# A change to a kernel

A Trainium2 kernel in raw Bass. Each change is traced through the code before it is run; then its result is given, and at the end why.

## The inputs

From the reference program:

~~~python
kernel_name = 'mk_decoder_postln_d1_seqx_r4_ef8fb2'
~~~

The reference program's inputs, by name, type and shape:

~~~text
x: float32 [16, 256, 256]
ctx_1024: float32 [16, 77, 256]
L0_attn_in_w: float32 [512, 256]
L0_attn_in_b: float32 [512]
L0_attn_conv_w: float32 [512, 1, 4]
L0_attn_conv_b: float32 [512]
L0_attn_xp_w: float32 [32, 512]
L0_attn_xp_b: float32 [32]
L0_attn_out_w: float32 [256, 16]
L0_attn_out_b: float32 [256]
L0_xattn_gamma_media: float32 [256]
L0_xattn_beta_media: float32 [256]
L0_xattn_gamma_lat: float32 [256]
L0_xattn_beta_lat: float32 [256]
L0_xattn_Wq: float32 [256, 1024]
L0_xattn_bq: float32 [1024]
L0_xattn_Wkv: float32 [256, 2048]
L0_xattn_bkv: float32 [2048]
L0_xattn_Wo: float32 [1024, 256]
L0_xattn_bo: float32 [256]
L0_ffn_expert_embeddings: float32 [8, 256]
L0_ffn_first_linear: float32 [8, 512, 256]
L0_ffn_second_linear: float32 [8, 256, 512]
~~~

## The kernel

This version passes the check below. Parts that the changes do not touch are left out, as marked.

~~~python
from contextlib import ExitStack
import numpy as np
import concourse.bass as bass
from concourse import mybir
F32 = mybir.dt.float32
F32R = mybir.dt.float32r
U32 = mybir.dt.uint32
ALU = mybir.AluOpType
ACT = mybir.ActivationFunctionType
AX = mybir.AxisListType
P = 128
B, S, D = 16, 256, 256
# ... lines 13 to 16 left out
E, I = 8, 512
NTOK = B * S
CAP = NTOK // E
EPS = 1e-5
# ... lines 21 to 34 left out
ST = CAP // P
QSCALE = float(DH) ** -0.5
S0, T0, AVB, WOB, G0, NG = 0, 2, 3, 4, 5, 3
V_INB, V_CW, V_CB, V_BQ, V_BK, V_BV = 0, 4, 20, 24, 32, 40
V_GM, V_BM, V_GL, V_BL, V_N = 48, 50, 52, 54, 56
# ... lines 40 to 51 left out
OP = [u[0] for u in FLAT].index("op")
XP = [u[0] for u in FLAT].index("xp")
def need(eng, sem, value):
    if isinstance(value, int) and value <= 0:
        return
    eng.wait_ge(sem, value)
def at(b, value):
    return isinstance(b, int) and b == value
def build(nc, x, xT, ctxt, in_w, xp_w, out_w, vecs, vec16, Wq, Wkv, Wo, bo, emb, W1, W2, out):
    slots = nc.dram_tensor("slots", (TRASH + 4 * P, ROW), F32).ap()
    cxd_hi = nc.dram_tensor("cxd_hi", (P, KD, CT * P), F32).ap()
    cxd_lo = nc.dram_tensor("cxd_lo", (P, KD, CT * P), F32).ap()
    vcd_hi = nc.dram_tensor("vcd_hi", (CT * P, INNER), F32).ap()
    vcd_lo = nc.dram_tensor("vcd_lo", (CT * P, INNER), F32).ap()
    top = ExitStack()
    with top:
        def sb(name, shape, dt=F32, where=top):
            return where.enter_context(nc.sbuf_tensor(name, shape, dt))
        def sem(name):
            return top.enter_context(nc.semaphore(name))
        ps = top.enter_context(nc.psum_tensor("ps", [P, 8, 512], F32))
        ident = sb("ident", [P, P])
        powm = sb("powm", [P, 4])
        warm = sb("warm", [P, 4])
        rawbuf = ExitStack()
        raw = sb("raw", [P, 2, 1024], F32, rawbuf)
        rawbuf.close()
        inw_hi = sb("inw_hi", [P, KD, DI], F32R)
        inw_lo = sb("inw_lo", [P, KD, DI], F32R)
        MIXER = (("hp", [P, NC, S + TAPS - 1]),
                 ("cv", [P, NC, S]),
                 ("th", [P, NC, S]),
                 ("inw", [P, KD, DI]), ("xts", [P, KD, S]), ("xs", [P, NT, D]))
        mixer = ExitStack()
        hp, cv, th, inw, xts, xs = [sb(name, shape, F32, mixer) for name, shape in MIXER]
        mixer.close()
        w1_hi0 = sb("w1_hi0", [P, KD * I], F32R)
        w1_lo0 = sb("w1_lo0", [P, KD * I], F32R)
        w2_hi0 = sb("w2_hi0", [P, I // P * D], F32R)
        w2_lo0 = sb("w2_lo0", [P, I // P * D], F32R)
        xsl0 = sb("xsl0", [P, ST, ROW])
        assert sum(int(np.prod(shape[1:])) for _, shape in MIXER) <= 2 * KD * I + 2 * I // P * D + ST * ROW
        one = ExitStack()
        def s1(name, shape, dt=F32):
            return sb(name, shape, dt, one)
        w_hi = s1("w_hi", [P, 4, 2048], F32R)
        w_lo = s1("w_lo", [P, 4, 2048], F32R)
        xpr = s1("xpr", [P, NC, 2 * NST])
# ... lines 100 to 113 left out
        initr = sb("initr", [P, ST, ROW], F32, clear)
        clear.close()
        lastrow = ExitStack()
        xrow_b = sb("xrow_b", [P, NT, ROW], F32, lastrow)
# ... lines 118 to 125 left out
        staging = sb("staging", [P, 6, 1024], F32, stage)
# ... lines 127 to 195 left out
        def s2(name, shape, dt=F32):
            return sb(name, shape, dt, two)
        wraw = s2("wraw", [P, E - 1, 2, 1024])
        w1_hi = [w1_hi0, s2("w1_hi1", [P, KD * I], F32R)]
        w1_lo = [w1_lo0, s2("w1_lo1", [P, KD * I], F32R)]
        w2_hi = [w2_hi0, s2("w2_hi1", [P, I // P * D], F32R)]
        w2_lo = [w2_lo0, s2("w2_lo1", [P, I // P * D], F32R)]
        w1r, w2r = raw[:, 0, :], raw[:, 1, :]
        def weights_in(e):
            return (w1r, w2r) if e == 0 else (wraw[:, e - 1, 0, :], wraw[:, e - 1, 1, :])
        xsl = [xsl0, s2("xsl1", [P, ST, ROW])]
        xs_hi = s2("xs_hi", [P, KD, CAP], F32R)
        xs_lo = s2("xs_lo", [P, KD, CAP], F32R)
        h_hi = s2("h_hi", [P, I // P, CAP], F32R)
        h_lo = s2("h_lo", [P, I // P, CAP], F32R)
        yo = [s2(f"yo{i}", [P, ST, D]) for i in range(2)]
        wm = s2("wm", [P, ST])
        wsl = s2("wsl", [P, E, ST])
        tku = s2("tku", [P, E, ST, 2], U32)
        blk = ExitStack()
        s2b = lambda name, shape: sb(name, shape, F32R, blk)
        sb("before_blk", [P, 2 * KD * S + 4 * I // P * S - 2048], F32, blk)
        bx_hi, bx_lo = s2b("bx_hi", [P, KD, S]), s2b("bx_lo", [P, KD, S])
        bh_hi, bh_lo = s2b("bh_hi", [P, I // P, S]), s2b("bh_lo", [P, I // P, S])
        blk.close()
        bs = [s2(f"bs{i}", [P, ST, ROW]) for i in range(2)]
        fo = [s2(f"fo{i}", [P, ST, D]) for i in range(2)]
        lo = s2("lo", [P, NT, D])
        s2("after_lo", [P, 4 * KD * S + 6 * I // P * S - 2048 - 2 * ST * ROW - 2 * ST * D - NT * D])
        f_st = s2("f_st", [P, E, ST, 6])
        f_mv = s2("f_mv", [P, E, ST, 2])
        f_vv = s2("f_vv", [P, E, ST])
        f_sd = s2("f_sd", [P, E, ST])
        f_r0 = s2("f_r0", [P, E, ST])
        f_cr = s2("f_cr", [P, E, ST])
        f_rs = s2("f_rs", [P, E, ST])
        f_nm = s2("f_nm", [P, E, ST])
        l_st = s2("l_st", [P, NT, 6])
        l_mv = s2("l_mv", [P, NT, 2])
        l_vv = s2("l_vv", [P, NT])
        l_rs = s2("l_rs", [P, NT])
        own_w = s2("own_w", [P, NT, 2])
        wd = s2("wd", [P, NT])
        two.close()
        vec_ld, inw_ld, xpr_ld, small_ld = sem("vec_ld"), sem("inw_ld"), sem("xpr_ld"), sem("small_ld")
        xT_ld, xT1_ld, x_ld, ctx_ld = sem("xT_ld"), sem("xT1_ld"), sem("x_ld"), sem("ctx_ld")
        part_ld = [sem(f"part_ld{i}") for i in range(8)]
        const_set, initr_set, init_st, zero_set = sem("const_set"), sem("initr_set"), sem("init_st"), sem("zero_set")
        w_hi_set, w_lo_set, xpw_set = sem("w_hi_set"), sem("w_lo_set"), sem("xpw_set")
        wk_lo_set, bvb_set, cvec_mm, cvec_set = sem("wk_lo_set"), sem("bvb_set"), sem("cvec_mm"), sem("cvec_set")
        bq_set = sem("bq_set")
        oww_ld, owx_set, ysh_set, ysl_set = sem("oww_ld"), sem("owx_set"), sem("ysh_set"), sem("ysl_set")
        s_mm, nmx_set, exp_set, rinv_set, norm_set, twice_set, pad_set = (
            sem("s_mm"), sem("nmx_set"), sem("exp_set"), sem("rinv_set"), sem("norm_set"), sem("twice_set"), sem("pad_set"))
        t_mm, pTh_set, pTl_set, av_mm, oTh_set, oTl_set, wo_mm = (
            sem("t_mm"), sem("pTh_set"), sem("pTl_set"), sem("av_mm"), sem("oTh_set"), sem("oTl_set"), sem("wo_mm"))
# ... lines 252 to 274 left out
        route_step, tot_set, cum_mm, seen_set, prod_set, rank_set, slot_set, sc_done = (
            sem("route_step"), sem("tot_set"), sem("cum_mm"), sem("seen_set"), sem("prod_set"), sem("rank_set"),
            sem("slot_set"), sem("sc_done"))
# ... lines 278 to 280 left out
        wh_set, wl_set = sem("wh_set"), sem("wl_set")
# ... lines 282 to 285 left out
        fstat_set, fsd_set, fnm_set, fo_set = sem("fstat_set"), sem("fsd_set"), sem("fnm_set"), sem("fo_set")
# ... lines 287 to 332 left out
        pZ_hi, pZ_lo = [part[:, 0:KT * S].rearrange("p (j s) -> p j s", j=KT) for part in (vst_hi, vst_lo)]
# ... lines 334 to 360 left out
        def _(sp):
# ... lines 362 to 368 left out
            def expert_weights(e):
                for part, w in enumerate((W1, W2)):
                    sp.dma_start(wraw[:, e - 1, part, :], w[e]).then_inc(ew_ld[e - 1], 16)
# ... lines 372 to 374 left out
            def keep_context(c):
                need(sp, cxl_set, c + 1)
                need(sp, cx_st, 32 * c)
                for d, part in zip(cx_tiles, (cx_hi, cx_lo)):
                    sp.dma_start(d[bass.ds(c, 1)].rearrange("o p k t -> (o p) k t"), ap(part[:])).then_inc(cx_st, 16)
            def keep_values(c):
                need(sp, vcl_set, 2 * c + 2)
                need(sp, vc_st, 32 * c)
                for d, part in zip(vc_tiles, (vst_hi, vst_lo)):
                    sp.dma_start(d[bass.ds(c, 1)].rearrange("o p n -> (o p) n"), ap(part[:])).then_inc(vc_st, 16)
# ... lines 385 to 391 left out
            def first():
# ... lines 393 to 411 left out
                for d, part in zip(cx_rows, (kv_hi[0], kv_lo[0])):
                    sp.dma_start(ap(part[:, :, S:KEYS]), d[0]).then_inc(kvc_ld, 16)
# ... lines 414 to 427 left out
            def body(b, par, have, had, tile):
# ... lines 429 to 446 left out
                if "nxt" in have:
                    need(sp, cx_st, 32 * tile + 32)
                    need(sp, k_mm, 8 * b)
                    for d, part in zip(cx_rows, (kv_hi[1 - par], kv_lo[1 - par])):
                        sp.dma_start(ap(part[:, :, S:KEYS]), d[bass.ds(a, 1)].rearrange("o p k t -> (o p) k t")
# ... lines 452 to 474 left out
            sp.wait_ge(sc_done, 64 * (B - 1))
# ... lines 476 to 482 left out
            sp.wait_ge(sc_done, 64 * B)
# ... lines 484 to 509 left out
            sp.wait_ge(sc_done, 64 * B + 64 * E)
        @block.tensor
        def _(pe):
# ... lines 513 to 700 left out
                unit("vc", 0, 1, 0, ps[:, 2, :])
                pe.wait_ge(hp_set, 2)
                pe.wait_ge(zero_set, 1)
                pe.wait_ge(wk_lo_set, 1)
                pe.wait_ge(w_lo_set, 3)
                unit("k", 0, 0, 0, ps[:, 7, :])
                pe.wait_ge(xa_set, 1)
                pe.wait_ge(w_lo_set, 5)
                unit("q", 0, 0, 0, ps[:, 5, :])
                pe.wait_ge(vcl_set, 2)
                unit("vc", 1, 1, 0, ps[:, 4, :])
                pe.wait_ge(kl_set, 1)
                unit("v", 0, 0, 0, ps[:, 7, :])
                pe.wait_ge(hp_set, 4)
            first()
            def rows(e, u, loaded):
                need(pe, xsl_ld[u], loaded)
                need(pe, xtl_set, 2 * stage(e))
                for k in range(KD):
                    for s in range(ST):
                        last = pe.transpose(ps[:, k, s * P:(s + 1) * P], xsl[u][:, s, k * P:(k + 1) * P], ident[:])
                    last.then_inc(xt_mm, 1)
            def inner(e, u, tiles=range(I // P)):
                need(pe, xtl_set, 2 * stage(e) + 2)
                need(pe, wl_set, 2 * e + 2)
                for i in tiles:
                    need(pe, hl_set, 4 * stage(e) - 3 + i)
                    for k in range(KD):
                        c = slice(k * I + i * P, k * I + (i + 1) * P)
                        last = three(ps[:, 2 + i, :], w1_hi[u][:, c], w1_lo[u][:, c], xs_hi[:, k, :], xs_lo[:, k, :],
                                     k == 0, k == KD - 1)
                    last.then_inc(h_mm, 1)
            def outer(e, u, pairs=range(ST // 2)):
                for pair in pairs:
                    need(pe, yo_set, 4 * e - 2 + 2 * pair)
                    for i in range(I // P):
                        if pair == 0:
                            need(pe, hl_set, 4 * stage(e) + i + 1)
                        for half in range(2):
                            s = 2 * pair + half
                            c = slice(i * D, (i + 1) * D)
                            last = three(ps[:, 6 + pair, half * D:(half + 1) * D], h_hi[:, i, s * P:(s + 1) * P],
                                         h_lo[:, i, s * P:(s + 1) * P], w2_hi[u][:, c], w2_lo[u][:, c],
                                         i == 0 and half == 0, i == I // P - 1)
                    last.then_inc(o_mm, 1)
            def block_inner(i):
                pe.wait_ge(xtl_set, 2)
                for k in range(KD):
                    c = slice(k * I + i * P, k * I + (i + 1) * P)
                    last = three(ps[:, B_MID[i], 0:S], w1_hi[0][:, c], w1_lo[0][:, c],
                                 bx_hi[:, k, :], bx_lo[:, k, :], k == 0, k == KD - 1)
                last.then_inc(h_mm, 1)
            def block_outer():
                pe.wait_ge(prod_set, B)
                for i in range(I // P):
                    pe.wait_ge(hl_set, i + 1)
                    for t in range(NT):
# ... lines 758 to 876 left out
            def last_inner(half, tiles):
                e, u = E - 1, 1
                need(pe, xtl_set, 2 * stage(e) + 2)
                need(pe, wl_set, 2 * e + 2)
# ... lines 881 to 909 left out
        def _(act):
            IDN = ACT.Identity
            def unit(name, idx, bb, par, g):
                if name == "k":
# ... lines 914 to 916 left out
                    act.activation(k_hi[:, idx % 2, :], g[:, 0:KCOL], IDN,
                                   bias=vec[:, V_BK + idx:V_BK + idx + 1]).then_inc(kh_set, 1)
                if name == "q":
# ... lines 920 to 922 left out
                    for c in range(2):
                        h = 2 * idx + c
                        last = act.activation(q_hi[:, idx % 2, c * S:(c + 1) * S], g[:, c * S:(c + 1) * S], IDN,
                                              bias=vec[:, V_BQ + h:V_BQ + h + 1])
# ... lines 927 to 932 left out
                if name == "in":
                    need(act, in_mm, 2 * bb + idx + 1)
                    need(act, cv_set, 4 * bb - 2 + 2 * idx)
                    for c in range(2):
                        ct = 2 * idx + c
                        last = act.activation(hp[:, ct, TAPS - 1:], g[:, c * S:(c + 1) * S], IDN,
                                              bias=vec[:, V_INB + ct:V_INB + ct + 1])
                    last.then_inc(hp_set, 1)
                if name == "xp":
                    need(act, xp_mm, bb + 1)
                    act.activation(ut[:], g[32:32 + NST, 0:S], IDN, bias=v16[:, 1:2], scale=0.5).then_inc(ut_set, 1)
                    need(act, ut_set, bb + 1)
                    act.activation(th2[:], ut[:], ACT.Tanh, scale=0.5).then_inc(th2_set, 1)
                    act.activation(e1[:], g[0:NST, 0:S], ACT.Exp, bias=v16[:, 0:1], scale=0.5).then_inc(e1_set, 1)
                    need(act, e1_set, bb + 1)
                    need(act, ys_set, bb)
                    act.activation(dec[:], e1[:], ACT.Exp, scale=-1.0).then_inc(dec_set, 1)
# ... lines 950 to 953 left out
                if name == "cT":
                    need(act, ctx_mm, bb + 1)
                    need(act, cxl_set, bb)
                    for k in range(KD):
                        last = act.activation(cfull[:, k, :], g[:, k * P:(k + 1) * P], IDN,
                                              bias=vec[:, V_BM + k:V_BM + k + 1], scale=vec[:, V_GM + k:V_GM + k + 1])
                    last.then_inc(cxf_set, 1)
                if name == "ln":
                    need(act, ln_mm, bb + 1)
                    need(act, kvl_set, 2 * bb)
                    for k in range(KD):
                        act.activation(full[:, k, 0:S], g[:, k * S:(k + 1) * S], IDN,
                                       bias=vec[:, V_BL + k:V_BL + k + 1],
                                       scale=vec[:, V_GL + k:V_GL + k + 1]).then_inc(lnf_set, 1)
# ... lines 968 to 976 left out
            def first_tap(bb, idx):
                need(act, hp_set, 2 * bb + idx + 1)
                need(act, h2_set, 2 * bb + idx - 1)
                for c in range(2):
                    ct = 2 * idx + c
                    act.activation(cv[:, ct, :], hp[:, ct, 0:S], IDN, bias=vec[:, V_CB + ct:V_CB + ct + 1],
                                   scale=vec[:, V_CW + 4 * ct:V_CW + 4 * ct + 1]).then_inc(tap_set[ct], 1)
# ... lines 984 to 987 left out
            def part1(e, u):
                if e:
                    act.wait_ge(ew_ld[e - 1], PART + 32)
                else:
                    act.wait_ge(w1r_ld, 16)
                if e > 1:
                    act.wait_ge(h_mm, 4 * stage(e) - 4)
                act.activation(w1_hi[u][:], weights_in(e)[0], ACT.Copy).then_inc(wh_set, 1)
            def part2(e, u):
                if e == 0:
                    act.wait_ge(w2r_ld, 16)
                if e > 1:
                    act.wait_ge(o_mm, 2 * e - 2)
                act.activation(w2_hi[u][:], weights_in(e)[1], ACT.Copy).then_inc(wh_set, 1)
            def parts(e, u):
                part1(e, u)
                part2(e, u)
            def tanh_half(b, u):
# ... lines 1006 to 1008 left out
                act.activation(th[:, 2 * u:2 * u + 2, :], cv[:, 2 * u:2 * u + 2, :], ACT.Tanh,
                               scale=0.5).then_inc(th_set, 1)
            def split_hi(chunks):
                for c in chunks:
                    _, which, half = CHUNKS[c]
                    act.wait_ge(part_ld[c], 16)
                    act.activation(w_hi[:, which, 1024 * half:1024 * (half + 1)], staged(c),
                                   ACT.Copy, scale=1.0 if which else QSCALE).then_inc(w_hi_set, 1)
# ... lines 1017 to 1055 left out
            def xparts(e):
                for k in range(KD):
                    need(act, xt_mm, 2 * e + k + 1)
                    need(act, h_mm, 4 * stage(e))
                    act.activation(xs_hi[:, k, :], ps[:, k, :], ACT.Copy).then_inc(xth_set, 1)
            def body(b, par, have, had, tile):
                for h in range(H):
# ... lines 1063 to 1070 left out
                    if here:
                        need(act, nmx_set, n + 1)
                        need(act, t_mm, 2 * n - 2)
                        for t in range(NT):
                            act.activation(prob[:, h % 2, t, 0:KEYS], ps[:, S0 + t, 0:KEYS], ACT.Exp,
                                           bias=nmx[:, h % 2, t:t + 1],
# ... lines 1077 to 1107 left out
                    if at(b, B - 1) and h == 0:
                        act.wait_ge(xp_mm, B)
                        part1(0, 0)
                    if at(b, B - 1) and h == 1:
                        act.wait_ge(xa_set, B)
                        part2(0, 0)
            bodies(act, body)
            def ending():
# ... lines 1116 to 1122 left out
                act.wait_ge(av_mm, n - 1)
                act.wait_ge(wo_mm, n - 3)
                act.activation(oT_hi[:, 0, :], ps[:, AVB, 0:S], ACT.Copy).then_inc(oTh_set, 1)
                act.wait_ge(av_mm, n)
                act.activation(oT_hi[:, 1, :], ps[:, G0 + 1, 0:S], ACT.Copy).then_inc(oTh_set, 1)
                unit("x2T", 0, B - 1, 0, ps[:, G0, :])
                act.wait_ge(x2T_set, B)
                act.activation(bx_hi[:], x2T[:], ACT.Copy).then_inc(xth_set, 2)
                second_weight(B - 1)
                block_relu()
                xparts(0)
                act.activation(warm[:], warm[:], ACT.Sqrt)
            def block_relu():
                for i in range(I // P):
                    act.wait_ge(h_mm, i + 1)
                    act.activation(bh_hi[:, i, :], ps[:, B_MID[i], 0:S],
                                   ACT.Relu).then_inc(hh_set, 1)
            ending()
            def relu(e, tiles=range(I // P)):
                for i in tiles:
                    need(act, h_mm, 4 * stage(e) + i + 1)
                    need(act, o_mm, 2 * e)
                    act.activation(h_hi[:, i, :], ps[:, 2 + i, :], ACT.Relu).then_inc(hh_set, 1)
            def deviation(part, e, tiles):
                act.wait_ge(fstat_set, 3 * part + 3)
                act.activation(f_sd[:, e, tiles], f_vv[:, e, tiles], ACT.Sqrt).then_inc(fsd_set, 1)
            def result(e, u, tiles=range(ST)):
                need(act, cols_set, 3 * e + 3)
                need(act, z_st, PART + 32 * (e - 1))
                for s in tiles:
                    if s % 2 == 0:
                        need(act, o_mm, 2 * e + s // 2 + 1)
                    act.activation(yo[u][:, s, :], ps[:, 6 + s // 2, (s % 2) * D:(s % 2 + 1) * D], ACT.Copy,
                                   scale=wsl[:, e, s:s + 1]).then_inc(yo_set, 1)
            def result_tile(e, u, n):
                s = T_ORDER[n]
                need(act, cols_set, 3 * e + 3)
                need(act, z_st, PART + 32 * (e - 1))
                act.wait_ge(block_mm, 2 + n)
                act.activation(yo[u][:, s, :], ps[:, 6 + s // 2, (s % 2) * D:(s % 2 + 1) * D], ACT.Copy,
                               scale=wsl[:, e, s:s + 1]).then_inc(yo_set, 1)
            def scale(e, tiles, part):
                need(act, fnm_set, 5 * (part + 1))
                need(act, sc_done, 64 * B + 64 * (e - 1))
                for s in tiles:
                    act.activation(fo[e % 2][:, s, :], yo[e % 2][:, s, :], IDN, bias=f_nm[:, e, s:s + 1],
                                   scale=f_rs[:, e, s:s + 1]).then_inc(fo_set, 1)
            relu(0)
            part1(1, 1)
            part2(1, 1)
            result(0, 0, (0, 1))
            xparts(1)
            result(0, 0, (2, 3))
            for e in range(1, E - 1):
                u = e % 2
                parts(e + 1, 1 - u)
                relu(e, range(0, 3))
                deviation(e - 1, e - 1, slice(0, ST))
                relu(e, range(3, 4))
                xparts(e + 1)
                scale(e - 1, (0, 1), e - 1)
                if e < E - 2:
                    result(e, u, (0, 1))
                    scale(e - 1, (2, 3), e - 1)
                    result(e, u, (2, 3))
                else:
                    result_tile(e, u, 0)
                    scale(e - 1, (2,), e - 1)
                    result_tile(e, u, 1)
                    scale(e - 1, (3,), e - 1)
                    for n in (2, 3):
                        result_tile(e, u, n)
            def last_relu(half, tiles):
                e = E - 1
                for i in tiles:
                    need(act, h_mm, 4 * stage(e) + 4 * half + i + 1)
                    act.wait_ge(block_mm, 1 + ST)
                    act.activation(h_hi[:, i, half * 256:half * 256 + 256], ps[:, H_LAST[half][i], 0:256],
                                   ACT.Relu).then_inc(hh_set, 1)
            last_relu(0, (0, 1, 2, 3))
            last_relu(1, (0, 1))
            deviation(E - 2, E - 2, slice(0, 3))
            deviation(E - 1, E - 2, slice(3, 4))
            scale(E - 2, T_ORDER[0:3], E - 2)
            scale(E - 2, T_ORDER[3:4], E - 1)
            last_relu(1, (2, 3))
            deviation(E, E - 1, slice(0, 2))
            deviation(E + 1, E - 1, slice(2, 4))
        @block.vector
        def _(dve):
            def minus(dst, src, hi):
                return dve.tensor_tensor(dst, src, ap(hi), ALU.subtract)
            def unit(name, idx, bb, par, g):
                if name == "k":
                    n = 8 * bb + idx
                    need(dve, kh_set, n + 1)
# ... lines 1219 to 1281 left out
            def part1(e, u):
                need(dve, wh_set, 2 * e + 1)
                minus(w1_lo[u][:], weights_in(e)[0], w1_hi[u][:]).then_inc(wl_set, 1)
            def part2(e, u):
                need(dve, wh_set, 2 * e + 2)
                minus(w2_lo[u][:], weights_in(e)[1], w2_hi[u][:]).then_inc(wl_set, 1)
            def parts(e, u):
                part1(e, u)
                part2(e, u)
            def context_stats(c):
# ... lines 1292 to 1296 left out
                dve.tensor_scalar(x_vv[:], x_mv[:, 1:2], EPS, None, ALU.add).then_inc(xstat_set, 1)
# ... lines 1298 to 1326 left out
            def mixed(b, par, tile, g=bank(OP)):
# ... lines 1328 to 1339 left out
                dve.tensor_scalar(a_vv[:, 0, :], a_mv[:, :, 1], 1.0, EPS, ALU.mult, ALU.add).then_inc(astat_set, 1)
                dve.tensor_scalar(a_vv[:, 1, :], a_mv[:, :, 1], 1.0 + EPS, EPS * EPS, ALU.mult,
# ... lines 1342 to 1359 left out
            def residual_stats(b, par, tile):
# ... lines 1361 to 1367 left out
                dve.tensor_scalar(c_vv[:, 0, :], c_mv[:, :, 1], 1.0, EPS, ALU.mult, ALU.add).then_inc(cstat_set, 1)
                if at(b, B):
                    return
                dve.tensor_scalar(c_vv[:, 1, :], c_mv[:, :, 1], 1.0 + EPS, EPS * EPS, ALU.mult,
# ... lines 1372 to 1397 left out
            def next_slots(b, par, tile):
# ... lines 1399 to 1408 left out
                dve.wait_ge(sc_done, 64 * (B - 2))
# ... lines 1410 to 1430 left out
            def last_slots():
# ... lines 1432 to 1441 left out
                dve.wait_ge(sc_done, 64 * (B - 1))
# ... lines 1443 to 1462 left out
            def first():
# ... lines 1464 to 1467 left out
                for i in range(2):
                    for part in (kv_hi[i], kv_lo[i]):
                        last = dve.memset(ap(part[:, :, KEYS:KCOL]), 0.0)
# ... lines 1471 to 1574 left out
            def xparts(e):
                for k in range(KD):
                    need(dve, xth_set, 2 * stage(e) + k + 1)
                    minus(xs_lo[:, k, :], ps[:, k, :], xs_hi[:, k, :]).then_inc(xtl_set, 1)
            def relu(e, tiles=range(I // P)):
                for i in tiles:
                    need(dve, hh_set, 4 * stage(e) + i + 1)
                    dve.scalar_tensor_tensor(out=h_lo[:, i, :], in0=ps[:, 2 + i, :], scalar=0.0, in1=ap(h_hi[:, i, :]),
                                             op0=ALU.max, op1=ALU.subtract).then_inc(hl_set, 1)
            def body(b, par, have, had, tile):
                for h in range(H):
# ... lines 1586 to 1601 left out
                    steps(b, par, h, "B", have, tile)
# ... lines 1603 to 1616 left out
                    steps(b, par, h, "E", have, tile)
                    if at(b, B - 1) and h == 1:
                        part1(0, 0)
                    if at(b, B - 1) and h == 2:
                        part2(0, 0)
            bodies(dve, body)
            def weights(e, u, loaded):
                need(dve, xsl_ld[u], loaded)
                dve.tensor_copy(tku[:, e], xsl[u][:, :, D:D + 2]).then_inc(cols_set, 1)
                dve.scalar_tensor_tensor(out=wm[:], in0=xsl[u][:, :, D + 4], scalar=float(e), in1=xsl[u][:, :, D + 3],
                                         op0=ALU.is_equal, op1=ALU.mult).then_inc(cols_set, 1)
                dve.wait_ge(cols_set, 3 * e + 2)
                dve.tensor_tensor(wsl[:, e], wm[:], xsl[u][:, :, D + 2], ALU.add).then_inc(cols_set, 1)
            def base_of(e, half):
                if e == 0:
                    dve.wait_ge(bs0_ld, PART + 16)
                else:
                    dve.wait_ge(bs_ld[half], 32 * e)
            def sums(e, half):
                u, o = e % 2, slice(2 * half, 2 * half + 2)
                dve.wait_ge(yo_set, 4 * e + 2 * half + 2)
                base_of(e, half)
                dve.tensor_tensor(yo[u][:, o, :], yo[u][:, o, :], bs[u][:, o, 0:D], ALU.add).then_inc(z_set, 1)
            def sum_tile(e, n):
                u, s = e % 2, T_ORDER[n]
                dve.wait_ge(yo_set, 4 * e + n + 1)
                base_of(e, s // 2)
                dve.tensor_tensor(yo[u][:, s, :], yo[u][:, s, :], bs[u][:, s, 0:D], ALU.add).then_inc(z_set, 1)
                dve.wait_ge(z_set, 2 * e + n + 1)
                return dve.bn_stats(f_st[:, e, s, :], yo[u][:, s, :])
            def variance(part, e, tiles):
                dve.wait_ge(fstat_set, 3 * part + 1)
                for s in range(ST)[tiles]:
                    last = dve.bn_aggr(f_mv[:, e, s, :], f_st[:, e, s, :])
                last.then_inc(fstat_set, 1)
                dve.wait_ge(fstat_set, 3 * part + 2)
                dve.tensor_scalar(f_vv[:, e, tiles], f_mv[:, e, tiles, 1], EPS, None, ALU.add).then_inc(fstat_set, 1)
            def moments(e):
                dve.wait_ge(z_set, 2 * e + 2)
                for s in range(ST):
                    last = dve.bn_stats(f_st[:, e, s, :], yo[e % 2][:, s, :])
                last.then_inc(fstat_set, 1)
                variance(e, e, slice(0, ST))
            def inverse(part, e, tiles, steps):
                o = (slice(None), e, tiles)
                dve.wait_ge(fsd_set, part + 1)
                dve.reciprocal(f_r0[o], f_sd[o]).then_inc(fnm_set, 1)
                dve.wait_ge(fnm_set, steps + 1)
                dve.scalar_tensor_tensor(out=f_cr[o], in0=f_r0[o], scalar=-0.5, in1=f_r0[o], op0=ALU.mult,
                                         op1=ALU.mult).then_inc(fnm_set, 1)
                dve.wait_ge(fnm_set, steps + 2)
                dve.tensor_tensor(f_cr[o], f_cr[o], f_vv[o], ALU.mult).then_inc(fnm_set, 1)
                dve.wait_ge(fnm_set, steps + 3)
                dve.scalar_tensor_tensor(out=f_rs[o], in0=f_cr[o], scalar=1.5, in1=f_r0[o], op0=ALU.add,
                                         op1=ALU.mult).then_inc(fnm_set, 1)
                dve.wait_ge(fnm_set, steps + 4)
            def shift(part, e, tiles):
                inverse(part, e, tiles, 5 * part)
                dve.scalar_tensor_tensor(out=f_nm[:, e, tiles], in0=f_mv[:, e, tiles, 0], scalar=-1.0,
                                         in1=f_rs[:, e, tiles], op0=ALU.mult, op1=ALU.mult).then_inc(fnm_set, 1)
            def block_moments():
                dve.wait_ge(acc_set, 2 + NT)
                for t in range(NT):
                    last = dve.bn_stats(l_st[:, t, :], acc[:, t, :])
                last.then_inc(acc_set, 1)
                dve.wait_ge(acc_set, 3 + NT)
                for t in range(NT):
                    last = dve.bn_aggr(l_mv[:, t, :], l_st[:, t, :])
                last.then_inc(acc_set, 1)
                dve.wait_ge(acc_set, 4 + NT)
                dve.tensor_scalar(l_vv[:], l_mv[:, :, 1], EPS, None, ALU.add).then_inc(acc_set, 1)
            def block_norm():
                dve.wait_ge(lrs_set, 1)
                for t in range(NT):
                    dve.tensor_scalar(lo[:, t, :], acc[:, t, :], l_mv[:, t, 0:1], l_rs[:, t:t + 1],
                                      ALU.subtract, ALU.mult).then_inc(acc_set, 1)
# ... lines 1693 to 1713 left out
            def ending():
# ... lines 1715 to 1736 left out
                chosen(B, 0, CT - 1)
                last_counts()
                first_weight(B, 0, CT - 1)
                last_places()
                unit("cum", 0, B - 1, 0, ps[:, G0 + 1, :])
                last_slots()
                block_relu(range(I // P))
                xparts(0)
                block_weights()
                weights(0, 0, 0)
                block_result()
            ending()
            relu(0)
            block_moments()
            part1(1, 1)
            dve.wait_ge(sc_done, 64 * B)
            part2(1, 1)
            block_norm()
            xparts(1)
            weights(1, 1, 16)
            sums(0, 0)
            for e in range(1, E - 1):
                u = e % 2
                sums(e - 1, 1)
                moments(e - 1)
                relu(e)
                shift(e - 1, e - 1, slice(0, ST))
                xparts(e + 1)
                parts(e + 1, 1 - u)
                weights(e + 1, 1 - u, 16 * ((e + 1) // 2) + (16 if u == 0 else 0))
                if e < E - 2:
                    sums(e, 0)
            for n in range(3):
                last = sum_tile(E - 2, n)
            last.then_inc(fstat_set, 1)
            variance(E - 2, E - 2, slice(0, 3))
            sum_tile(E - 2, 3).then_inc(fstat_set, 1)
            variance(E - 1, E - 2, slice(3, 4))
            def last_relu(half, tiles):
                for i in tiles:
                    o = slice(half * 256, half * 256 + 256)
                    dve.wait_ge(hh_set, 4 * E + 4 * half + i + 1)
                    dve.scalar_tensor_tensor(out=h_lo[:, i, o], in0=ps[:, H_LAST[half][i], 0:256], scalar=0.0,
                                             in1=ap(h_hi[:, i, o]), op0=ALU.max, op1=ALU.subtract).then_inc(hl_set, 1)
            def last_sums(tiles, part):
                e, u = E - 1, 1
                dve.wait_ge(z_st, PART + 32 * (E - 2))
                for s in tiles:
                    dve.wait_ge(o_mm, 2 * (E - 2) + s + 1)
                    base_of(e, s // 2)
                    dve.scalar_tensor_tensor(out=yo[u][:, s, :], in0=ps[:, Y_LAST[s], 0:D], scalar=wsl[:, e, s:s + 1],
                                             in1=bs[u][:, s, 0:D], op0=ALU.mult, op1=ALU.add).then_inc(z_set, 1)
                    dve.wait_ge(z_set, 2 * (E - 2) + ST + s + 1)
                    last = dve.bn_stats(f_st[:, e, s, :], yo[u][:, s, :])
                last.then_inc(fstat_set, 1)
                variance(part, e, slice(tiles[0], tiles[-1] + 1))
            def last_scale(tiles, part):
                e, u = E - 1, 1
                inverse(part, e, slice(tiles[0], tiles[-1] + 1), 5 * E + 4 * (part - E))
                dve.wait_ge(sc_done, 64 * B + 64 * (E - 2))
                for s in tiles:
                    dve.tensor_scalar(fo[u][:, s, :], yo[u][:, s, :], f_mv[:, e, s, 0:1], f_rs[:, e, s:s + 1],
                                      ALU.subtract, ALU.mult).then_inc(fo_set, 1)
            last_relu(0, (0, 1, 2, 3))
            last_relu(1, (0, 1))
            shift(E - 2, E - 2, slice(0, 3))
            shift(E - 1, E - 2, slice(3, 4))
            last_relu(1, (2, 3))
            last_sums((0, 1), E)
            last_sums((2, 3), E + 1)
            last_scale((0, 1), E)
            last_scale((2, 3), E + 1)
        @block.gpsimd
        def _(pool):
            pool.memset(ident[:], 0.0).then_inc(route_step, 1)
            pool.memset(ap(upper[:]), 1.0).then_inc(route_step, 1)
            pool.memset(ap(ones[:]), 1.0)
            pool.memset(powm[:], -0.5)
            pool.wait_ge(route_step, 2)
            pool.affine_select(out=ident[:], in_=ident[:], compare_op=ALU.not_equal, fill=1.0, base=0,
                               pattern=[[-1, P]], channel_multiplier=1)
            pool.affine_select(out=upper[:], in_=ap(upper[:]), compare_op=ALU.is_ge, fill=0.0, base=0,
                               pattern=[[1, P]], channel_multiplier=-1).then_inc(const_set, 1)
            def scatter(rows):
                for t in range(NT):
                    for c in range(2):
                        pool.indirect_dma_start(
                            slots, bass.IndirectOffsetOnAxis(slot_u[:, 2 * t + c:2 * t + c + 1], 0),
                            rows[:, t, :], None).then_inc(sc_done, 16)
            def context_norm(c):
                need(pool, xstat_set, 3 * c + 3)
                pool.tensor_tensor(x_rs[:], x_vv[:], powm[:, 0:1], ALU.pow).then_inc(xrs_set, 1)
                need(pool, ctx_mm, c)
                need(pool, xrs_set, c + 1)
                pool.tensor_scalar(cxn[:], cxs[:], x_mv[:, 0:1], x_rs[:], ALU.subtract,
                                   ALU.mult).then_inc(cxn_set, 1)
            def context_lo(c):
                need(pool, cxh_set, c + 1)
                pool.tensor_tensor(cx_lo[:], cfull[:], ap(cx_hi[:]), ALU.subtract).then_inc(cxl_set, 1)
            def powers(a):
                need(pool, astat_set, 6 * a + 6)
                pool.tensor_tensor(a_rs[:].rearrange("p c t -> p (c t)"),
                                   a_vv[:].rearrange("p c t -> p (c t)"), powm[:],
# ... lines 1840 to 1911 left out
            def body(b, par, have, had, tile):
                for h in range(H):
# ... lines 1914 to 1938 left out
                    if h == 3 and "prv" in have:
# ... lines 1940 to 1942 left out
                        need(pool, sc_done, 64 * (b - 1))
# ... lines 1944 to 1992 left out
                        pool.tensor_tensor(slot_a[:], slot_b[:], trash[:], ALU.subtract).then_inc(route_step, 1)
                        need(pool, route_step, r + 5)
                        pool.tensor_tensor(slot_b[:], slot_a[:], keep[:], ALU.mult).then_inc(route_step, 1)
                        need(pool, route_step, r + 6)
                        pool.tensor_tensor(slot_a[:], slot_b[:], trash[:], ALU.add).then_inc(route_step, 1)
                        need(pool, route_step, r + 7)
                        for t in range(NT):
                            pool.tensor_scalar(xrow[:, t, D + 1:D + 2], slot_a[:, t, 0:1], slot_a[:, t, 1:2], None, ALU.min)
                        pool.tensor_copy(slot_u[:], slot_a[:].rearrange("p t c -> p (t c)")).then_inc(slot_set, 1)
            bodies(pool, body)
            ending()
            def gather(e):
                pool.wait_ge(cols_set, 3 * e + 1)
                if e == 1:
                    pool.wait_ge(own_st, PART + 16)
                pool.wait_ge(z_st, PART + 32 * e + (32 if e == E - 1 else 0))
                for s in range(ST):
                    pool.indirect_dma_start(bs[e % 2][:, s, :], None, slots,
                                            bass.IndirectOffsetOnAxis(tku[:, e, s, 1:2], 0)).then_inc(bs_ld[s // 2], 16)
            def finished(e, tiles, order=range(ST)):
                if e == 0:
                    pool.wait_ge(xo_st, 16 * (B - 1))
                if e == 1:
                    pool.wait_ge(last_st, PART + 16)
                need(pool, sc_done, 64 * B + 64 * e)
                for n in tiles:
                    s = order[n]
                    pool.wait_ge(fo_set, 4 * e + n + 1)
                    pool.indirect_dma_start(out, bass.IndirectOffsetOnAxis(tku[:, e, s, 0:1], 0), fo[e % 2][:, s, :],
                                            None).then_inc(sc_done, 16)
            pool.wait_ge(acc_set, 5 + NT)
            pool.tensor_tensor(l_rs[:], l_vv[:], powm[:, 0:NT], ALU.pow).then_inc(lrs_set, 1)
            for e in range(1, E - 1):
                gather(e)
                finished(e - 1, range(ST))
            gather(E - 1)
            finished(E - 2, range(ST), T_ORDER)
            finished(E - 1, range(ST))
def kernel(**inputs):
    import concourse.bacc as bacc
    from concourse.bass_utils import run_bass_kernel_spmd
    g = {k: np.asarray(v) for k, v in inputs.items()}
    def cols(v):
        return v.reshape(-1, P).T
    def blocks(m):
        return m.reshape(-1, P, m.shape[-1]).transpose(1, 0, 2)
    cw = g["L0_attn_conv_w"][:, 0, :].reshape(NC, P, TAPS).transpose(1, 0, 2).reshape(P, NC * TAPS)
    bkv = g["L0_xattn_bkv"]
    vecs = np.concatenate([
# ... lines 2042 to 2069 left out
    out = nc.dram_tensor("out_0", (NTOK + CAP, D), F32, kind="ExternalOutput").ap()
# ... lines 2071 to 2073 left out
~~~

## The check

Each version is built for the chip and then run in the instruction-level simulator with its race detector on. The run must end, and the outputs must be finite and agree with the reference within bounds. A version can fail by a data race, a semaphore race, a deadlock, NaN or inf, wrong values, a read of memory that it has not written, or a refusal by the build. The simulator fills memory that was never written with NaN and refuses most reads of bytes that still belong to an earlier tile.

## Change 1, to the kernel above

~~~diff
--- before.py
+++ after.py
@@ -2014,7 +2014,7 @@
                     pool.wait_ge(xo_st, 16 * (B - 1))
                 if e == 1:
                     pool.wait_ge(last_st, PART + 16)
-                need(pool, sc_done, 64 * B + 64 * e)
+                pass
                 for n in tiles:
                     s = order[n]
                     pool.wait_ge(fo_set, 4 * e + n + 1)
~~~

### Trace

1. The diff has one hunk, in `finished(e, tiles, order)` on the pool queue. `need(pool, sc_done, 64 * B + 64 * e)` becomes `pass`. It touches semaphore `sc_done`, DRAM tensor `out`, and the buffers `fo[0]`, `fo[1]` that the scatters read. No shape, index, bank or operand changes.

2. Numbers: B = 16, E = 8, CAP = 4096/8 = 512, ST = 4. Routing scatters take `sc_done` to 64·16 = 1024. Each `finished(e)` issues four `indirect_dma_start(out, ...)` with `.then_inc(sc_done, 16)`, so 64 per expert. The removed waits were 1024 (e=0), 1088 (e=1), 1152 (e=2), up to 1472 (e=7).

3. First trip, e=0: can expert 0 issue before the routing scatters land? It still waits `fo_set >= 1`. That comes from `scale(0, ...)`, behind `fnm_set >= 5`, from `shift(0, ...)` on the vector queue. Vector ran `dve.wait_ge(sc_done, 64 * B)` before `part2(1, 1)`, ahead of that shift. All 1024 have arrived, so e=0 closes.

4. Trip e=1: what remains is `last_st`, then `fo_set >= 5..8`. These come from `scale(1, ...)`, whose own wait is `need(act, sc_done, 64*B + 64*(e-1))` = 1024, already met by routing alone. Between the two trips the pool runs `gather(2)`, waiting on `cols_set >= 7` and `z_st`; neither counts expert 0's scatters into `out`. So expert 1's four scatters may issue with expert 0's in flight.

5. Does the shared queue order them? Both come from GpSimd. The Trainium skill's DMA page says two DMAs through the same engine are not ordered for writes, that nothing orders them across the 16 engines, and that the completion semaphore is the ordering to use. Issue order supplies no completion order.

6. Who counts on that order? Scalar's `scale(2, ...)` rewrites `fo[0]` after `sc_done >= 1024 + 64 = 1088`, meant as "expert 0's four scatters have read `fo[0]`". Before the change, expert 1's increments could not begin until 1088 was reached. Now eight increments of 16 can be outstanding at this wait: four from expert 0, four from expert 1. Three of expert 0's plus one of expert 1's also give 64. The same DMA page warns of this arithmetic for DMAs in flight that share a semaphore.

7. Does another line hold expert 1's increments until after scalar passes 1088? Expert 1's scatters need only `fo_set` 5 to 8, and `scale(1, ...)` precedes `scale(2, ...)` in scalar order. They can run before or during that wait. Vector's sums and `z_st` concern `yo`, not the `out` scatters. Nothing printed closes it.

8. Middle trip, e=4: `scale(4)` waits for 1024 + 192 = 1216, meant as experts 0 to 2. Expert 3's scatters issue on `fo_set >= 13..16` without waiting for expert 2's. The threshold is ambiguous again, and `fo[0]` may still be read by expert 2.

9. Last trips: `finished(E - 2, ...)` and `finished(E - 1, ...)` run back to back. `last_scale` waits for 1024 + 384 = 1408, meant as experts 0 to 5, before writing `fo[1]`. Expert 6's increments may fill in for expert 5's. SP's final `sp.wait_ge(sc_done, 64 * B + 64 * E)` = 1536 is the full total, so it remains exact and the run ends without deadlock.

10. Can two experts' scatters meet in `out`? It has NTOK + CAP rows, so 512 are spare. If unfinished or empty slots are sent there, two experts may write the same spare row unordered. The lines filling column D are left out, so this DRAM conflict stays possible, unproved.

11. Would values differ? Expert 0's scatters usually end well before expert 1's results exist, because a whole expert of matmul, activation and statistics lies between. The simulated numbers are probably right; the missing ordering is what the race detector would report.

12. Ranking: first is that the `sc_done` waits from 1088 to 1408 may be met by different increments. The `fo` overwrite follows from that ambiguity, and the spare-row overlap depends on unseen indices. Deadlock, NaN and build refusal have no support. The forecast is a semaphore race on `sc_done`, with a data race on `out` or `fo` as the nearest alternative.

Verdict before the run: it fails with a semaphore race (chance of passing: 10 in 100).

### Result

The version failed with a data race.

~~~text
RaceCondition: Single-core race (core 0)
WRITE(out_0) without proper synchronization with prior op WRITE(out_0) that updates sc_done to 1040, but this WRITE only waited on sc_done >= 1024. Both are SDMA packets (numbered per (queue, engine) ring, over the whole run, in the order their producers registered them): prior is packet #68 on SWDGE queue 0 (qPoolDynamic) engine 0; current is packet #76 on SWDGE queue 0 (qPoolDynamic) engine 0: same ring (engine 0), but no packet from #68 up to (not including) #76 carries DMB or WB, and a bit on the later packet itself orders nothing before it. Remedy: DMB or WB on the earlier packet (or one  [cut]
Prior Instruction I-19632 :  PL DMACopy out=[dt.float32@out_0_set:[[256, 4608], [1, 256]]] in=[dt.float32@fo0_set:[[1024, 128], [1, 256]], dt.uint32@tku_set:[[64, 128], [1, 1]], R[Pool_last_index_19630]] queue=qPoolDynamic mode=Copy oob_is_err=True cce_op=AluOpType.bypass single_packet=False ant_dge_precooked=False  update:S[sc_done]+=16
Current Instruction I-19663 :  PL DMACopy out=[dt.float32@out_0_set:[[256, 4608], [1, 256]]] in=[dt.float32@fo1_set:[[1024, 128], [1, 256]], dt.uint32@tku_set+8:[[64, 128], [1, 1]], R[Pool_last_index_19661]] queue=qPoolDynamic mode=Copy oob_is_err=True cce_op=AluOpType.bypass single_packet=False ant_dge_precooked=False  update:S[sc_done]+=16
~~~

## Why change 1 failed

Another version passed the same check. Against the failing version (the hunks that bear on the fault; 10 others are left out):

~~~diff
--- before.py
+++ after.py
@@ -2014,7 +2021,7 @@
                     pool.wait_ge(xo_st, 16 * (B - 1))
                 if e == 1:
                     pool.wait_ge(last_st, PART + 16)
-                pass
+                need(pool, sc_done, 64 * B + 64 * e)
                 for n in tiles:
                     s = order[n]
                     pool.wait_ge(fo_set, 4 * e + n + 1)
~~~

The removed `need(pool, sc_done, 64 * B + 64 * e)` was what made expert e's scatters wait for expert e-1's. The first four `out` scatters take `sc_done` from 1024 to 1088, and the first of them reaches 1040. That is I-19632, reading `fo0`. I-19663 reads `fo1` and `tku_set+8`; one expert holds 4·2 = 8 index elements, so this is expert 1, s = 0. The `sc_done` bound it inherits is 1024, likely through `fo_set` from `scale(1, ...)`, whose own wait is 64·16 + 0. The wait for 1088 is gone, so two writes of `out_0` are unordered.

The deciding rule is in the message and the Trainium skill's DMA page: a shared ring does not order writes; the completion semaphore does. The restored `need` cures this. The ten other hunks are left out as not bearing on the fault.

A chip could be harmed. `scatter` sends the same `rows[:, t, :]` to two slots, so both copies carry the same column D, which becomes the index `tku[:, e, s, 0:1]`. Two experts therefore likely write one `out` row, and an earlier expert's late write could win. Which tokens experts 0 and 1 share, and the chip's result, are not run.

The trace in hindsight. Step 4 had the exact pair: expert 1's scatters "may issue with expert 0's in flight". Step 10 then treated an overlap in `out` as a matter of spare rows, "possible, unproved", and step 12 ranked `sc_done` ambiguity first.

Step 10 never asked whether real tokens appear under two experts. The printed loop `for c in range(2)` scatters one unchanged `rows[:, t, :]` twice, and `weights` copies columns D and D+1 into `tku`, so the destination index is likely duplicated across experts. The message describes both writes as the whole of `out_0` (4608 rows). Write against write on `out` is the fault it reports, met at expert 1's first scatter, before the `scale(2, ...)` wait for 1088 on which step 6 rested.

In the passing version the restored wait also holds back expert 1's increments until 1088. Step 11's "probably right" values had no check of which expert's write must land last.

To carry over. When a wait between two batches of indirect scatters into one DRAM tensor is removed, check first whether the batches can name the same rows, by tracing who writes the index column; sharing the GpSimd queue does not order their writes.
